# A change to a kernel

A Trainium2 kernel in raw Bass. Each change is traced through the code before it is run; then its result is given, and at the end why.

## The inputs

The reference program's inputs, by name, type and shape:

~~~text
x: float32 [4, 512, 256]
ctx_1024: float32 [4, 512, 256]
g_xattn: float32 [2]
g_ffn: float32 [2]
L0_xattn_wq: float32 [256, 256]
L0_xattn_bq: float32 [256]
L0_xattn_wk: float32 [256, 256]
L0_xattn_bk: float32 [256]
L0_xattn_wv: float32 [256, 256]
L0_xattn_bv: float32 [256]
L0_xattn_wo: float32 [256, 256]
L0_xattn_bo: float32 [256]
L0_xattn_pos_bias: float32 [512, 512]
L0_xattn_gamma: float32 [256]
L0_xattn_beta: float32 [256]
L0_xattn_w1: float32 [256, 1024]
L0_xattn_b1: float32 [1024]
L0_xattn_w2: float32 [1024, 256]
L0_xattn_b2: float32 [256]
L0_ffn_w_router: float32 [8, 256]
L0_ffn_w1_stack: float32 [8, 256, 256]
L0_ffn_w2_stack: float32 [8, 256, 256]
L0_ffn_ws1: float32 [512, 256]
L0_ffn_ws2: float32 [256, 512]
L1_xattn_Wq: float32 [256, 256]
L1_xattn_Wk: float32 [256, 256]
L1_xattn_Wv: float32 [256, 256]
L1_xattn_gru_wih: float32 [768, 256]
L1_xattn_gru_whh: float32 [768, 256]
L1_xattn_gru_bih: float32 [768]
L1_xattn_gru_bhh: float32 [768]
L1_xattn_slot_norm_w: float32 [256]
L1_xattn_input_norm_w: float32 [256]
L1_ffn_router_w: float32 [8, 256]
L1_ffn_gate_w: float32 [8, 256, 512]
L1_ffn_gate_b: float32 [8, 512]
L1_ffn_up_w: float32 [8, 256, 512]
L1_ffn_up_b: float32 [8, 512]
L1_ffn_down_w: float32 [8, 512, 256]
L1_ffn_down_b: float32 [8, 256]
~~~

## The kernel

This version passes the check below. Parts that the changes do not touch are left out, as marked.

~~~python
from contextlib import ExitStack
import numpy as np
import concourse.bass as bass
from concourse import mybir
from concourse.alu_op_type import AluOpType as ALU
P = 128
F32 = mybir.dt.float32
F32R = mybir.dt.float32r
BF16 = mybir.dt.bfloat16
I32 = mybir.dt.int32
U32 = mybir.dt.uint32
ACT = mybir.ActivationFunctionType
AX = mybir.AxisListType.X
B, T, D = 4, 512, 256
TT = T // P
C = D // P
# ... lines 17 to 24 left out
G = 256
CAP = B * T + G
NG = B * T * 2 // G + E
XROWS = E * CAP + 2 * G
ITERS = 3
PAIRS = B // 2
ORDER_A = {
    "pe": "turn0 turn1 qk0 qk1 v0 v1 den0 num0 den1 attn0 num1 attn1 aT0 hid0 aT1 hid1 ffn0 ffn1 "
# ... lines 33 to 56 stand in the diff
COLS = {}
for _name, _n in (("bq", C), ("bk", C), ("bv", C), ("gamma", C), ("beta", C), ("b1", HC), ("w_in", C), ("w_slot", C),
                  ("bih", 3 * C), ("bhh", 3 * C), ("gate_b", E * F2 // P), ("up_b", E * F2 // P)):
    _at = sum(n for _, n in COLS.values())
    COLS[_name] = (_at, _n)
NCOLS = sum(n for _, n in COLS.values())
ROWS = {"bo": 0, "gamma": D, "beta": 2 * D, "b2": 3 * D, "g": 4 * D}
NROWS = 4 * D + 4
def build(nc, x, ctx_in, cols, rows, wq, wk, wv, wo, pos_bias, w1, w2, router1, m1_w1, m1_w2, ws1, ws2,
          Wq, Wk, Wv, wih, whh, router2, gate_w, up_w, down_w, down_b, out):
    top = ExitStack()
    with top:
        def sb(name, shape, dt=F32, where=None):
            return (where or top).enter_context(nc.sbuf_tensor(name, shape, dt))
        sems = {}
        def sem(name):
            if name not in sems:
                sems[name] = top.enter_context(nc.semaphore(name))
            return sems[name]
        x_base = nc.dram_tensor("x_base", (2, B, T, D), F32, kind="Internal").ap()
# ... lines 77 to 97 left out
        dest = [sb(f"dest{m}", [P, B, TT, 2], I32) for m in range(2)]
        share = [sb(f"share{m}", [P, B, TT, 2]) for m in range(2)]
        carry = sb("carry", [P, TT + 1, E])
        expert_of = sb("expert_of", [P, B, TT, 2])
        source = sb("source", [P, B, TT, 2], I32)
        table = [sb(f"table{m}", [1, 64], I32) for m in range(2)]
        tfi = sb("tfi", [P, 2, E], I32)
        two = range(2)
        X = [sb(f"X{h}", [P, TT, D]) for h in two]
        EMB = [sb(f"EMB{h}", [P, TT, D]) for h in two]
        S0 = [sb(f"S0{h}", [P, C, T]) for h in two]
        S1 = [sb(f"S1{h}", [P, TT, D]) for h in two]
        S2 = [sb(f"S2{h}", [P, TT, D]) for h in two]
        HB = [sb(f"HB{h}", [P, HC, T]) for h in two]
        RT = [sb(f"RT{h}", [P, 2, C, T], F32R) for h in two]
        st6 = [sb(f"st6{h}", [P, TT, 6]) for h in two]
        mv = [sb(f"mv{h}", [P, TT, 2]) for h in two]
        ve = [sb(f"ve{h}", [P, TT]) for h in two]
        rstd = [sb(f"rstd{h}", [P, TT]) for h in two]
        kb = [sb(f"kb{h}", [P, 2, C]) for h in two]
        RTM = [sb(f"RTM{h}", [P, 8, TT, E]) for h in two]
        rix = [sb(f"rix{h}", [P, TT, E], U32) for h in two]
        rbf = [sb(f"rbf{h}", [P, 2, TT, E], BF16) for h in two]
        ONCE = {"act": ("tanh_g", "hbq", "w3_hi", "ew", "gt_hi", "hbg"),
                "dve": ("w3_split", "bb", "g1", "be1", "row_max", "wmax", "ewT", "gt_lo", "gbias"),
                "pe": ("ewT_ps", "gt_ps")}
        def once(ins, name):
            who = next(k for k in ONCE if name in ONCE[k])
            ins.then_inc(sem(f"{who}_once"), 1)
        def after(eng, name):
            who = next(k for k in ONCE if name in ONCE[k])
            eng.wait_ge(sem(f"{who}_once"), ONCE[who].index(name) + 1)
# ... lines 130 to 160 left out
        def moe_buffers(m, f):
# ... lines 162 to 167 left out
            w.split = [sb(f"split{m}{i}", [P, 2, w.cols], F32R, st) for i in two]
# ... lines 169 to 175 left out
        part_m[0].close()
        part_a.close()
        part_c = ExitStack()
        VW = sb("VW", [P, 2, C, D], F32R, part_c)
        GT = sb("GT", [P, 2, C, D], F32R, part_c)
        WIH = sb("WIH", [P, 2, C, 3 * D], F32R, part_c)
        WHH = sb("WHH", [P, 2, C, 3 * D], F32R, part_c)
        KK = [sb(f"KK{h}", [P, 2, C, T], F32R, part_c) for h in two]
        HT = [sb(f"HT{h}", [P, C, T], F32, part_c) for h in two]
        HTS = [sb(f"HTS{h}", [P, 2, C, T], F32R, part_c) for h in two]
        VP = [sb(f"VP{h}", [P, TT, D + 4], F32, part_c) for h in two]
        SM = [sb(f"SM{h}", [P, 5, TT], F32, part_c) for h in two]
        gbias = sb("gbias", [P, 3 * C], F32, part_c)
        XN = [sb(f"XN{h}", [P, TT, D], F32, part_c) for h in two]
        SN = [sb(f"SN{h}", [P, TT, D], F32, part_c) for h in two]
        CN = [sb(f"CN{h}", [P, TT, D], F32, part_c) for h in two]
        raw_wih = HB[0][:, 0:3, :].rearrange("p a b -> p (a b)").rearrange("p (c o) -> p c o", c=C)
        raw_wv = HB[0][:, 3, :].rearrange("p (c o) -> p c o", c=C)
        raw_whh = HB[1][:, 0:3, :].rearrange("p a b -> p (a b)").rearrange("p (c o) -> p c o", c=C)
        raw_q = HB[1][:, 3, :].rearrange("p (c o) -> p c o", c=C)
        raw_k = HB[1][:, 4, :].rearrange("p (c o) -> p c o", c=C)
        rows_h = [HB[h][:, 4:8, :].rearrange("p a b -> p (a b)").rearrange("p (k j d) -> p k j d", k=2, d=D) for h in two]
        def gate_slot(h, d, k):
            if d == 0:
                return HB[h][:, 4 + k]
            return (S1[h][:, 0:2].rearrange("p j d -> p (j d)"), S1[h][:, 2:4].rearrange("p j d -> p (j d)"), S0[h][:, 0], S0[h][:, 1])[k]
        part_c.close()
        moe_buffers(1, F2)
        DB = sb("DB", [P, E, D], F32, part_m[1])
        hbg = sb("hbg", [P, E * F2 // P], F32, part_m[1])
        part_m[1].close()
        pairs = [(pair, 2 * pair + h, h) for pair in range(PAIRS) for h in two]
        of_pair = [[(n, h) for p_, n, h in pairs if p_ == pair] for pair in range(PAIRS)]
        def stages_a(engine):
            for pair in range(PAIRS):
# ... lines 211 to 217 stand in the diff
            def one(item, pair, it):
                stage, h = item[:-1], int(item[-1])
                if stage[0] == "+":
                    stage, it = stage[1:], it + 1
                elif stage[0] == ">":
                    stage, pair, it = stage[1:], pair + 1, 0
                elif stage[0] == "!":
                    stage, it = stage[1:], it if it == ITERS - 1 else ITERS
                elif ":" in stage:
                    when, stage = stage.split(":")
                    pair, it = (pair + 1, 0) if (pair, it) == (0, int(when)) else (PAIRS, 0)
                if pair < PAIRS and it < ITERS:
                    yield stage, 2 * pair + h, h % 2, it, (pair * ITERS + it) * 2 + h
            for item in before.split():
                yield from one(item, 0, 0)
            for pair in range(PAIRS):
                for it in range(ITERS):
                    for item in each.split():
                        yield from one(item, pair, it)
                for item in behind.split():
                    yield from one(item, pair, ITERS - 1)
        def slot_count(n, it):
            return n // 2 * (ITERS + 1) + it + 1
        def split_count(n, it):
            return n // 2 * ITERS + it + 1
# ... lines 243 to 252 stand in the diff
            return slice(at, at + P)
        def down_weights(m, w, f):
            at = w.ups * C * w.fc * P + f * D
            return slice(at, at + D)
        def expert_sources(m, e):
            srcs = (m1_w1, m1_w2) if m == 0 else (gate_w, up_w, down_w)
            at = 0
            for src in srcs:
# ... lines 261 to 264 left out
        def bounds(eng, m, e):
            return (eng.value_load(table[m][0:1, e:e + 1], min_val=0, max_val=NG - 1),
                    eng.value_load(table[m][0:1, E + e:E + e + 1], min_val=1, max_val=NG))
# ... lines 268 to 280 left out
        def attention_weights(sp):
            for h in two:
                sp.wait_ge(sem(f"x_out{h}"), 16 * PAIRS)
            for dst, src in ((raw_wv, Wv), (raw_q, Wq), (raw_k, Wk), (raw_wih, wih), (raw_whh, whh)):
                sp.dma_start(dst, src.rearrange("(c p) o -> p c o", p=P)).then_inc(sem("cw_raw"), 16)
        def group_in(sp, m, t):
            r = sp.value_load(table[m][0:1, bass.ds(t + 2 * E, 1)], min_val=0, max_val=XROWS - G)
            sp.dma_start(moe[m].xg[:], routed[m][bass.ds(r, G), :].rearrange("(a p) d -> p a d", p=P)).then_inc(sem(f"m{m}_xg"), 16)
        def first_group_in(sp, m):
            sp.wait_ge(sem(f"m{m}_table"), 1)
            for e in range(E):
                r = sp.value_load(table[m][0:1, 2 * E + 32 + e:2 * E + 33 + e], min_val=0, max_val=XROWS - G)
# ... lines 293 to 295 left out
            for h in two:
                sp.wait_ge(sem(f"scattered{h}"), 16 * 2 * TT * PAIRS * (m + 1))
# ... lines 298 to 316 left out
        def weights_hi(pool, m, e):
            w = moe[m]
            if e >= 2:
                done = pool.value_load(table[m][0:1, e - 1:e], min_val=1, max_val=NG - 1)
# ... lines 321 to 360 left out
        def moe_dve(dve, m):
# ... lines 362 to 367 left out
            for e in range(E):
                lo, hi = bounds(dve, m, e)
                with dve.Fori(lo, hi) as t:
                    for f in range(w.fc):
                        dve.wait_ge(sem(f"m{m}_act"), t * w.fc + f + 1)
                        a = w.act[:, f % 2]
                        if m == 0:
                            dve.scalar_tensor_tensor(out=w.h[:, f], in0=PS[:, f, 0:G], scalar=0.0, in1=a[:, 0],
                                                     op0=ALU.max, op1=ALU.mult).then_inc(sem(f"m{m}_h"), 1)
                        else:
                            dve.scalar_tensor_tensor(out=a[:, 0], in0=a[:, 0], scalar=1.0, in1=a[:, 1],
                                                     op0=ALU.add, op1=ALU.mult).then_inc(sem(f"m{m}_silu"), 1)
                            dve.wait_ge(sem(f"m{m}_silu"), t * w.fc + f + 1)
                            dve.scalar_tensor_tensor(out=w.h[:, f], in0=PS[:, f, G:2 * G], scalar=col("up_b", e * w.fc + f),
                                                     in1=a[:, 0], op0=ALU.add, op1=ALU.mult).then_inc(sem(f"m{m}_h"), 1)
# ... lines 383 to 434 left out
        def table_dve(dve, m, step, chained):
# ... lines 436 to 459 left out
            step(dve.tensor_tensor(tf[:, 6].rearrange("p (t e) -> p t e", e=E), past, tf[:, 1, 0:E].unsqueeze(1).to_broadcast(shape), ALU.mult))
# ... lines 461 to 464 left out
            step(dve.tensor_scalar(tf[:, 5, 0:32], tf[:, 5, 0:32], float(CAP), None, ALU.mult))
            chained()
            step(dve.scalar_tensor_tensor(out=tf[:, 5, 96:128], in0=tf[:, 5, 64:96], scalar=float(G), in1=tf[:, 5, 0:32], op0=ALU.mult, op1=ALU.add))
            chained()
            step(dve.tensor_copy(table[m][:, 2 * E + 32:3 * E + 32], tf[0:1, 7, 0:E]))
            step(dve.tensor_copy(table[m][:, 0:E], tf[0:1, 3, 0:E]))
            step(dve.tensor_copy(table[m][:, E:2 * E], tf[0:1, 2, 0:E]))
            dve.tensor_copy(table[m][:, 2 * E:2 * E + 32], tf[0:1, 5, 96:128]).then_inc(sem(f"m{m}_table"), 1)
            step(dve.scalar_tensor_tensor(out=tf[:, 0, 0:E], in0=tf[:, 3, 0:E], scalar=float(G), in1=ebase[:], op0=ALU.mult, op1=ALU.subtract))
            which = tf[:, 4].rearrange("p (q e) -> p q e", e=E)
            shape = [P, B * TT * 2, E]
# ... lines 476 to 478 left out
            step(dve.tensor_tensor(which, which, tf[:, 0, 0:E].unsqueeze(1).to_broadcast(shape), ALU.mult))
            chained()
            step(dve.tensor_reduce(tf[:, 1, 0:B * TT * 2], which, AX, ALU.add))
            chained()
            dve.tensor_tensor(source[:].rearrange("p n j k -> p (n j k)"), tf[:, 1, 0:B * TT * 2],
# ... lines 484 to 486 left out
        def _(sp):
            sp.dma_start(rowv[:], rows.partition_broadcast(P)).then_inc(sem("const_in"), 16)
            sp.dma_start(colv[:], cols).then_inc(sem("const_in"), 16)
            def load_next(n):
# ... lines 491 to 493 left out
                sp.dma_start(NC[:], ctx_in[n].rearrange("(j p) d -> p j d", p=P)).then_inc(sem("next_in"), 16)
            def load_residual(n, h):
                if n >= 2:
                    sp.wait_ge(sem(f"x_out{h}"), 16 * (n // 2))
                sp.dma_start(X[h][:], x[n].rearrange("(j p) d -> p j d", p=P)).then_inc(sem(f"x_in{h}"), 16)
# ... lines 499 to 504 left out
            sp.dma_start(S2[0][:].rearrange("p j d -> p (j d)").rearrange("p (c o) -> p c o", c=C), ws1.rearrange("(c p) o -> p c o", p=P)).then_inc(sem("w1_in"), 16)
# ... lines 506 to 511 left out
            for m in two:
# ... lines 513 to 516 left out
                sp.dma_start(outputs.rearrange("(k p q) d -> k p q d", k=3, p=P)[k],
                             zeros[:].unsqueeze(1).to_broadcast([P, NG * G // P // 3, D]))\
                  .then_inc(sem("outputs_filled"), 16)
            for n in two:
                load_residual(n, n)
            raw_in(sp, 0, 0)
            for stage, n, h in stages_a("sp"):
                if stage == "in":
# ... lines 525 to 530 stand in the diff
                    if n + 2 < B:
                        load_residual(n + 2, h)
                    if n == 1:
                        raw_in(sp, 0, 1)
            moe_sp(sp, 0, attention_weights)
            for pair in range(PAIRS):
# ... lines 537 to 543 stand in the diff
                    raw_in(sp, 1, 0)
                for n, h in of_pair[pair]:
                    sp.wait_ge(sem("batch_c"), n + 1)
                    sp.dma_start(x_base[1, n].rearrange("(j p) d -> p j d", p=P), X[h][:]).then_inc(sem(f"x_out{h}"), 16)
            for h in two:
                sp.wait_ge(sem(f"x_out{h}"), 16 * 2 * PAIRS)
            sp.dma_start(DB[:], down_b.rearrange("e d -> (e d)").partition_broadcast(P).rearrange("p (e d) -> p e d", d=D)).then_inc(sem("db_in"), 16)
            first_group_in(sp, 1)
            moe_sp(sp, 1, lambda sp: raw_in(sp, 1, 1))
            for pair in range(PAIRS):
                for n, h in of_pair[pair]:
                    if pair:
                        sp.wait_ge(sem(f"x_out{h}"), 16 * (2 * PAIRS + pair))
                    sp.dma_start(X[h][:], x_base[1, n].rearrange("(j p) d -> p j d", p=P)).then_inc(sem(f"x_in{h}"), 16)
                for n, h in of_pair[pair]:
                    sp.wait_ge(sem("combined"), B + n + 1)
                    sp.dma_start(out[n].rearrange("(j p) d -> p j d", p=P), X[h][:]).then_inc(sem(f"x_out{h}"), 16)
            for h in two:
                sp.wait_ge(sem(f"x_out{h}"), 16 * 3 * PAIRS)
        @block.gpsimd
        def _(pool):
# ... lines 565 to 579 left out
            ln = [0]
            def power(h):
                ln[0] += 1
                pool.wait_ge(sem("var_ready"), ln[0])
                pool.tensor_tensor(rstd[h][:], ve[h][:], minus_half[:], ALU.pow).then_inc(sem("rstd_ready"), 1)
            def scatter(m, n, h):
                pool.wait_ge(sem("dest"), m * B + n + 1)
                for j in range(TT):
                    for kk in range(2):
                        pool.indirect_dma_start(out=routed[m], out_offset=bass.IndirectOffsetOnAxis(ap=dest[m][:, n, j, kk:kk + 1], axis=0),
                                                in_=S2[h][:, j], in_offset=None).then_inc(sem(f"scattered{h}"), 16)
            for h in two:
# ... lines 592 to 601 left out
            raw_ws1 = S2[0][:].rearrange("p j d -> p (j d)").rearrange("p (c o) -> p c o", c=C)
            raw_r = [HB[1][:, 7, m * C * E:(m + 1) * C * E].rearrange("p (c o) -> p c o", c=C) for m in two]
            split = [(raw_r[0], rw[0][:], rw[1][:]), (raw_r[1], rw[2][:], rw[3][:]),
                     (raw_w1, W1[:, 0], W1[:, 1]), (raw_ws1, WS1[:, 0], WS1[:, 1])]
            for raw, hi, lo in split:
                pool.tensor_copy(hi, raw).then_inc(sem("pool_c"), 1)
            for k, (raw, hi, lo) in enumerate(split):
                pool.wait_ge(sem("pool_c"), 13 + k + 1)
                pool.tensor_tensor(lo, raw, hi.bitcast(F32), ALU.subtract).then_inc(sem("w1_split"), 1)
            for stage, n, h in stages_a("pool"):
                if stage == "in":
                    power(h)
# ... lines 614 to 620 stand in the diff
                    if n == 0:
                        after(pool, "be1")
                    pool.tensor_tensor(S1[h][:], S2[h][:], tiles(row("gamma")), ALU.mult).then_inc(sem("atok"), 1)
                    pool.wait_ge(sem("atok"), 2 * n + 1)
                    pool.tensor_tensor(S1[h][:], S1[h][:], tiles(bb[:]), ALU.add).then_inc(sem("atok"), 1)
                    pool.wait_ge(sem(f"x_in{h}"), 16 * (n // 2 + 1))
                    pool.tensor_tensor(X[h][:], X[h][:], tiles(be1[:]), ALU.add).then_inc(sem("xbeta"), 1)
                elif stage == "ffn":
# ... lines 629 to 635 left out
            pool.wait_ge(sem("batch_a"), B)
# ... lines 637 to 645 left out
            def all_stored(m):
                pool.wait_ge(sem("source"), m + 1)
                total = pool.value_load(table[m][0:1, 2 * E - 1:2 * E], min_val=1, max_val=NG)
# ... lines 649 to 653 left out
            for stage, n, h, it, q in stages_c("pool"):
                if stage == "gather":
                    if n == 1:
                        after(pool, "gt_ps")
# ... lines 658 to 660 left out
                elif stage in ("slots", "ctx", "ve"):
# ... lines 662 to 671 left out
                elif stage == "scatter":
                    if n == B - 2:
                        pool.wait_ge(sem("batch_c"), B)
# ... lines 675 to 681 left out
            for pair in range(PAIRS):
                for n, h in of_pair[pair]:
                    if pair:
                        pool.wait_ge(sem("combined"), B + n - 1)
                    gather(1, n, h)
        @block.scalar
        def _(act):
            for m in two:
# ... lines 690 to 697 left out
            def turned_hi(m, n, h):
                act.wait_ge(sem("xnT_ps"), m * B + n + 1)
                act.activation(RT[h][:, 0], banks(h, 2), ACT.Copy).then_inc(sem("xnT_hi"), 1)
            def route_exp(m, n, h):
                act.wait_ge(sem("rt_sub"), m * B + n + 1)
                act.activation(RTM[h][:, 1], RTM[h][:, 0], ACT.Exp).then_inc(sem("rt_exp"), 1)
            for stage, n, h in stages_a("act"):
# ... lines 705 to 707 left out
                elif stage == "qk":
                    if n == 0:
                        after(act, "wmax")
# ... lines 711 to 713 left out
                        after(act, "hbq")
                        after(act, "ewT_ps")
# ... lines 716 to 722 left out
                    for c in range(C):
                        ins = act.activation(S0[h][:, c], bank(h, 2 + c), ACT.Exp, bias=kb[h][:, 1, c:c + 1])
# ... lines 725 to 728 left out
                elif stage == "aT":
                    act.wait_ge(sem("aT_ps"), n + 1)
                    for c in range(C):
                        act.activation(RT[h][:, 0, c], bank(h, 2 + c), ACT.Identity, bias=col("beta", c), scale=col("gamma", c))
                        act.activation(S0[h][:, c], bank(h, 2 + c), ACT.Identity, bias=col("beta", c), scale=col("gamma", c))\
# ... lines 734 to 750 left out
            after(act, "gt_ps")
            once(act.activation(GT[:, 0], PS[:, 7, :].rearrange("p (c o) -> p c o", c=C), ACT.Copy), "gt_hi")
            for stage, n, h, it, q in stages_c("act"):
                if stage == "ctxT":
                    act.wait_ge(sem("inT_ps"), B + n + 1)
                    for c in range(C):
                        act.activation(S0[h][:, c], bank(h, c), ACT.Copy, scale=col("w_in", c))
                        ins = act.activation(RT[h][:, 0, c], bank(h, c), ACT.Copy, scale=col("w_in", c))
                    ins.then_inc(sem("inT_hi"), 1)
                elif stage == "slotT":
                    act.wait_ge(sem("aT_ps"), B + n + 1)
                    act.activation(HT[h][:], banks(h, 2), ACT.Copy).then_inc(sem(f"slot_new{h}"), 1)
                    act.activation(HTS[h][:, 0], banks(h, 2), ACT.Copy).then_inc(sem(f"slot_hi{h}"), 1)
                elif stage == "kk":
                    act.wait_ge(sem("kk_ps"), n + 1)
                    act.wait_ge(sem("inT_lo"), B + n + 1)
                    for c in range(C):
                        act.activation(S0[h][:, c], bank(h, c), ACT.Copy, scale=col("w_slot", c))
                        ins = act.activation(KK[h][:, 0, c], bank(h, c), ACT.Copy, scale=col("w_slot", c))
                    ins.then_inc(sem("kk_hi"), 1)
                elif stage == "v":
                    act.wait_ge(sem("v_ps"), B + n + 1)
                    act.activation(EMB[h][:], token_banks(h, 2), ACT.Copy).then_inc(sem("v_out"), 1)
                elif stage == "sq":
# ... lines 775 to 777 left out
                    act.activation(S0[h][:], HT[h][:], ACT.Square).then_inc(sem("slot_sq"), 1)
                elif stage == "sn":
                    act.wait_ge(sem("sn"), q + 1)
                    act.activation(RT[h][:, 0], S0[h][:], ACT.Copy).then_inc(sem("sn_hi"), 1)
                elif stage in ("expA", "expB"):
                    if q == 0:
                        act.wait_ge(sem("cw_lo"), 3)
                    for j in (0, 1) if stage == "expA" else (2, 3):
                        act.wait_ge(sem("smax"), TT * q + j + 1)
                        act.activation(HB[h][:, j], bank(h, j), ACT.Exp, bias=SM[h][:, 1, j:j + 1], scale=1.0 / 16,
                                       accum_out=SM[h][:, 2, j:j + 1]).then_inc(sem("sexp"), 1)
# ... lines 789 to 818 left out
            after(act, "hbg")
            moe_act(act, 1)
        @block.vector
        def _(dve):
            k = [0]
            def step(ins):
                k[0] += 1
                ins.then_inc(sem("dve_step"), 1)
            def chained():
                dve.wait_ge(sem("dve_step"), k[0])
            ln = [0]
            def normalise(h, src, dst, eps, final):
                for j in range(TT):
                    ins = dve.bn_stats(st6[h][:, j], src[:, j])
                step(ins)
                chained()
                for j in range(TT):
                    ins = dve.bn_aggr(mv[h][:, j], st6[h][:, j])
                step(ins)
                chained()
                dve.tensor_scalar(ve[h][:], mv[h][:, :, 1], eps, None, ALU.add).then_inc(sem("var_ready"), 1)
                ln[0] += 1
                dve.wait_ge(sem("rstd_ready"), ln[0])
                for j in range(TT):
                    ins = dve.tensor_scalar(dst[:, j], src[:, j], mv[h][:, j, 0:1], rstd[h][:, j:j + 1], ALU.subtract, ALU.mult)
# ... lines 844 to 846 left out
            def choose(m, n, h, eps, gate):
                R = RTM[h]
                lg = bank(h, 0)[:, 0:TT * E].rearrange("p (j e) -> p j e", e=E)
                q = m * B + n
# ... lines 851 to 859 left out
                step(dve.tensor_tensor(R[:, 1], R[:, 1], R[:, 7, :, 2:3].to_broadcast([P, TT, E]), ALU.mult))
# ... lines 861 to 887 left out
                step(dve.tensor_scalar(R[:, 7, :, 6], R[:, 7, :, 5], tanh_g[:, gate:gate + 1], None, ALU.mult))
                chained()
                step(dve.tensor_tensor(share[m][:, n], R[:, 2, :, 0:2], R[:, 7, :, 6:7].to_broadcast([P, TT, 2]), ALU.mult))
                dve.wait_ge(sem("chosen"), q + 1)
                step(dve.tensor_copy(carry[:, 0], carry[:, TT]))
            def place(m, n, h):
                R = RTM[h]
                q = m * B + n
# ... lines 896 to 899 left out
                for kk in range(2):
                    step(dve.tensor_tensor(R[:, 4 + kk], R[:, 4 + kk], R[:, 0], ALU.mult))
# ... lines 902 to 905 left out
            def turned_lo(m, n, h):
                dve.wait_ge(sem("xnT_hi"), m * B + n + 1)
                lo_part(h, banks(h, 2), "xnT_lo")
            def embed(n, h):
# ... lines 910 to 913 left out
                normalise(h, NX, S1[h], 1e-5, step)
                chained()
                dve.tensor_tensor(EMB[h][:], S1[h][:], NC[:], ALU.add).then_inc(sem("emb"), 1)
            dve.wait_ge(sem("pool_c"), 11)
            for h in two:
                embed(h, h)
            after(dve, "w3_hi")
            once(dve.tensor_tensor(W3[:, 1].rearrange("p w c o -> p w (c o)"), HB[1][:, 0:3, :],
                                   W3[:, 0].rearrange("p w c o -> p w (c o)").bitcast(F32), ALU.subtract), "w3_split")
            after(dve, "tanh_g")
# ... lines 924 to 929 stand in the diff
                elif stage == "turn":
                    dve.wait_ge(sem("inT_hi"), n + 1)
                    lo_part(h, banks(h, 0), "inT_lo")
                elif stage == "qk":
                    if n == 0:
                        dve.wait_ge(sem("pool_c"), 13)
                        once(dve.tensor_reduce(wmax[:], HB[0][:, 0:TT, :], AX, ALU.max), "row_max")
                        after(dve, "row_max")
                        once(dve.tensor_scalar(wmax[:], wmax[:], -1.0, None, ALU.mult), "wmax")
                        after(dve, "ewT_ps")
# ... lines 940 to 947 left out
                    step(dve.tensor_scalar(HB[h][:, 6:8], HB[h][:, 6:8], 0.5, 0.5, ALU.mult, ALU.add))
                elif stage == "v":
                    dve.wait_ge(sem("v_ps"), n + 1)
                    dve.wait_ge(sem("ek"), n + 1)
                    dve.tensor_tensor(HB[h][:, 2:4], HB[h][:, 0:2], banks(h, 0), ALU.mult).then_inc(sem("ekv"), 1)
                elif stage == "den":
                    dve.wait_ge(sem("den_ps"), n + 1)
                    step(dve.reciprocal(S0[h][:], banks(h, 2)))
                elif stage == "num":
                    dve.wait_ge(sem("num_ps"), n + 1)
                    chained()
                    step(dve.tensor_tensor(S0[h][:], banks(h, 0), S0[h][:], ALU.mult))
                    chained()
                    for c in range(C):
                        ins = dve.scalar_tensor_tensor(out=HB[h][:, 4 + c], in0=S0[h][:, c], scalar=col("bv", c),
                                                       in1=HB[h][:, 6 + c], op0=ALU.add, op1=ALU.mult)
                    ins.then_inc(sem("yT"), 1)
                elif stage == "attn":
                    dve.wait_ge(sem("attn_ps"), n + 1)
                    dve.wait_ge(sem("embo"), n + 1)
                    step(dve.tensor_tensor(S1[h][:], token_banks(h, 0), EMB[h][:], ALU.add))
# ... lines 969 to 971 left out
                    else:
                        dve.wait_ge(sem(f"scattered{h}"), 16 * 2 * TT * (n // 2))
                    normalise(h, S1[h], S2[h], 1e-5, lambda ins: ins.then_inc(sem("r_norm"), 1))
                elif stage == "aT":
                    for c in range(C):
                        dve.wait_ge(sem("aT"), C * n + c + 1)
                        dve.tensor_tensor(RT[h][:, 1, c], S0[h][:, c], RT[h][:, 0, c].bitcast(F32), ALU.subtract).then_inc(sem("aT_lo"), 1)
# ... lines 979 to 982 left out
                elif stage == "ffn":
                    dve.wait_ge(sem("ffn_ps"), n + 1)
                    dve.wait_ge(sem("atok"), 2 * n + 2)
                    step(dve.tensor_tensor(S2[h][:], token_banks(h, 0), S1[h][:], ALU.add))
                    chained()
                    normalise(h, S2[h], S1[h], 1e-5, step)
                    chained()
                    dve.wait_ge(sem("xbeta"), n + 1)
                    step(dve.tensor_tensor(S1[h][:], S1[h][:], tiles(g1[:]), ALU.mult))
                    chained()
                    step(dve.tensor_tensor(X[h][:], X[h][:], S1[h][:], ALU.add))
                    chained()
                    normalise(h, X[h], S2[h], 1e-5, lambda ins: ins.then_inc(sem("xn"), 1))
                elif stage == "xnT":
                    turned_lo(0, n, h)
                elif stage == "logits":
                    choose(0, n, h, 0.0, 2)
                elif stage == "rank":
# ... lines 1001 to 1006 stand in the diff
                                             scalar=tanh_g[:, 2:3],
                                             in1=X[h][:].rearrange("p j d -> p (j d)"), op0=ALU.mult, op1=ALU.add)\
                       .then_inc(sem("batch_a"), 1)
            dve.wait_ge(sem("m0_table"), 1)
            moe_dve(dve, 0)
            def combine(m, n, h):
                x_t = residual(n, h) if m == 0 else X[h]
# ... lines 1014 to 1020 stand in the diff
                        ins = dve.scalar_tensor_tensor(out=x_t[:, j], in0=rows_h[h][:, kk, j], scalar=share[m][:, n, j, kk:kk + 1],
                                                       in1=x_t[:, j], op0=ALU.mult, op1=ALU.add)
                        if kk == 1 and j == TT - 1:
                            ins.then_inc(sem("combined"), 1)
                        elif j == TT - 1:
                            step(ins)
                            chained()
            after(dve, "gt_hi")
            once(dve.tensor_tensor(GT[:, 1], PS[:, 7, :].rearrange("p (c o) -> p c o", c=C), GT[:, 0].bitcast(F32), ALU.subtract), "gt_lo")
            step(dve.tensor_tensor(gbias[:, 0:4], col("bih", 0, 4), col("bhh", 0, 4), ALU.add))
            chained()
            step(dve.tensor_scalar(gbias[:, 0:4], gbias[:, 0:4], 0.5, None, ALU.mult))
            once(dve.tensor_scalar(gbias[:, 4:6], col("bhh", 4, 2), 0.5, None, ALU.mult), "gbias")
            for stage, n, h, it, q in stages_c("dve"):
                if stage == "combine":
# ... lines 1036 to 1065 stand in the diff
                elif stage == "slotT":
                    dve.wait_ge(sem(f"slot_hi{h}"), split_count(n, 0))
                    dve.tensor_tensor(HTS[h][:, 1], banks(h, 2), HTS[h][:, 0].bitcast(F32), ALU.subtract).then_inc(sem(f"slot_lo{h}"), 1)
                elif stage == "kk":
                    dve.wait_ge(sem("kk_hi"), n + 1)
                    dve.tensor_tensor(KK[h][:, 1], S0[h][:], KK[h][:, 0].bitcast(F32), ALU.subtract).then_inc(sem("kk_lo"), 1)
                elif stage == "ve":
                    dve.wait_ge(sem("ss_ps"), q + 1)
                    dve.tensor_scalar(ve[h][:], bank(h, 0)[:, 0:TT], 1.0 / D, 1e-6, ALU.mult, ALU.add).then_inc(sem("var_ready"), 1)
                    ln[0] += 1
                    dve.wait_ge(sem("rstd_ready"), ln[0])
                    for j in range(TT):
                        ins = dve.tensor_scalar(S1[h][:].rearrange("p j d -> p (j d)")[:, j * P:(j + 1) * P], ident[:], rstd[h][:, j:j + 1], None, ALU.mult)
                    ins.then_inc(sem("diag"), 1)
                elif stage == "sn":
                    dve.wait_ge(sem("rsb_ps"), q + 1)
                    dve.tensor_tensor(S0[h][:], HT[h][:], bank(h, 1).unsqueeze(1).to_broadcast([P, C, T]), ALU.mult).then_inc(sem("sn"), 1)
                elif stage == "snlo":
                    dve.wait_ge(sem("sn_hi"), q + 1)
                    dve.tensor_tensor(RT[h][:, 1], S0[h][:], RT[h][:, 0].bitcast(F32), ALU.subtract).then_inc(sem("sn_lo"), 1)
                elif stage in ("maxA", "maxB"):
                    for j in (0, 1) if stage == "maxA" else (2, 3):
                        dve.wait_ge(sem("score_ps"), TT * q + j + 1)
                        step(dve.tensor_reduce(SM[h][:, 0, j:j + 1], bank(h, j), AX, ALU.max))
                        chained()
                        dve.tensor_scalar(SM[h][:, 1, j:j + 1], SM[h][:, 0, j:j + 1], -1.0 / 16, None, ALU.mult).then_inc(sem("smax"), 1)
                elif stage == "vp":
                    dve.wait_ge(sem("sexp"), TT * (q + 1))
                    if it == 0:
                        dve.wait_ge(sem("v_out"), n + 1)
                    step(dve.reciprocal(SM[h][:, 3], SM[h][:, 2]))
                    chained()
                    dve.tensor_copy(VP[h][:, :, D:D + 1], SM[h][:, 3].unsqueeze(2))
                    for j in range(TT):
                        ins = dve.tensor_scalar(VP[h][:, j, 0:D], EMB[h][:, j], SM[h][:, 3, j:j + 1], None, ALU.mult)
                    ins.then_inc(sem("vp"), 1)
                elif stage == "upd":
                    dve.wait_ge(sem("upd_ps"), q + 1)
                    if n >= 2 and it == 0:
                        dve.wait_ge(sem(f"scattered{h}"), 16 * 2 * TT * (PAIRS + 1))
                    step(dve.tensor_scalar(SM[h][:, 0], banks(h, 0, TT)[:, :, D], 1e-6, None, ALU.add))
                    chained()
                    step(dve.reciprocal(SM[h][:, 4], SM[h][:, 0]))
                    chained()
                    for j in range(TT):
                        ins = dve.tensor_scalar(S2[h][:, j], bank(h, j)[:, 0:D], SM[h][:, 4, j:j + 1], None, ALU.mult)
# ... lines 1112 to 1115 left out
                elif stage in ("ga", "gb"):
                    d = "ab".index(stage[1])
                    dve.wait_ge(sem("r_out"), C * q + d + 1)
                    step(dve.scalar_tensor_tensor(out=gate_slot(h, d, 3), in0=gate_slot(h, d, 0), scalar=1.0, in1=gate_slot(h, d, 1), op0=ALU.add, op1=ALU.mult))
# ... lines 1120 to 1122 left out
                elif stage in ("za", "zb"):
# ... lines 1124 to 1126 left out
                    step(dve.scalar_tensor_tensor(out=gate_slot(h, d, 1), in0=gate_slot(h, d, 2), scalar=1.0, in1=gate_slot(h, d, 0), op0=ALU.add, op1=ALU.mult))
                    chained()
                    ins = dve.scalar_tensor_tensor(out=HT[h][:, d], in0=gate_slot(h, d, 1), scalar=0.5, in1=gate_slot(h, d, 3), op0=ALU.mult, op1=ALU.add)
                    if stage == "zb":
                        ins.then_inc(sem(f"slot_new{h}"), 1)
                elif stage == "lo":
                    dve.wait_ge(sem(f"slot_hi{h}"), split_count(n, it))
                    dve.tensor_tensor(HTS[h][:, 1], HT[h][:], HTS[h][:, 0].bitcast(F32), ALU.subtract).then_inc(sem(f"slot_lo{h}"), 1)
                elif stage == "final":
                    dve.wait_ge(sem("final_ps"), n + 1)
                    if n >= 2:
                        dve.wait_ge(sem(f"x_out{h}"), 16 * (PAIRS + 1))
                    step(dve.scalar_tensor_tensor(out=X[h][:].rearrange("p j d -> p (j d)"), in0=banks(h, 0).rearrange("p b t -> p (b t)"),
                                                  scalar=tanh_g[:, 1:2], in1=residual(n, h)[:].rearrange("p j d -> p (j d)"), op0=ALU.mult, op1=ALU.add))
                    chained()
                    normalise(h, X[h], S2[h], 1e-5, lambda ins: ins.then_inc(sem("batch_c"), 1))
# ... lines 1143 to 1152 left out
            for pair in range(PAIRS):
                for n, h in of_pair[pair]:
                    combine(1, n, h)
        @block.tensor
        def _(pe):
# ... lines 1158 to 1162 left out
            def parts(t, *at):
                return tuple(t[(slice(None), i) + at] for i in two)
            def turn_xn(m, n, h, ready):
                pe.wait_ge(sem(ready), n + 1)
                turn(h, 2, S2[h], "xnT_ps")
            def logits(m, n, h):
                pe.wait_ge(sem("xnT_lo"), m * B + n + 1)
# ... lines 1170 to 1174 left out
            def ranks(m, n, h):
                pe.wait_ge(sem("chosen"), m * B + n + 1)
# ... lines 1177 to 1180 left out
            for stage, n, h in stages_a("pe"):
# ... lines 1182 to 1186 left out
                elif stage == "qk":
                    if n == 0:
                        after(pe, "w3_split")
                    if n == 1:
                        after(pe, "ewT")
# ... lines 1192 to 1200 left out
                    if n == 0:
                        after(pe, "ew")
# ... lines 1203 to 1207 left out
                elif stage == "v":
# ... lines 1209 to 1215 left out
                    for j in range(TT):
                        for c in range(C):
                            ins = pe.transpose(token_banks(h, 2)[:, j, c * P:(c + 1) * P], S0[h][:, c, j * P:(j + 1) * P], ident[:])
                    ins.then_inc(sem("ek_ps"), 1)
                elif stage in ("den", "num"):
                    pe.wait_ge(sem("ek" if stage == "den" else "ekv"), n + 1)
                    if n == 0:
                        after(pe, "ewT")
# ... lines 1224 to 1229 left out
                elif stage == "attn":
# ... lines 1231 to 1237 left out
                elif stage == "aT":
                    pe.wait_ge(sem("r_norm"), n + 1)
                    turn(h, 2, S2[h], "aT_ps")
                elif stage == "hid":
                    pe.wait_ge(sem("aT_lo"), C * (n + 1))
# ... lines 1243 to 1268 left out
                elif stage == "table":
# ... lines 1270 to 1274 left out
                            ins = pe.matmul(token_banks(h, 2)[:, j], HB[h][:, f, j * P:(j + 1) * P], WS2[:, f], start=f == 0, stop=f == SC - 1)
                    ins.then_inc(sem("shared_ps"), 1)
            pe.wait_ge(sem("m0_table"), 1)
            moe_pe(pe, 0)
            pe.wait_ge(sem("cw_raw"), 80)
            for c in range(C):
                for o in range(C):
                    ins = pe.matmul(PS[:, 7, c * D:(c + 1) * D], raw_k[:, o, c * P:(c + 1) * P], raw_q[:, o], start=o == 0, stop=o == C - 1)
# ... lines 1283 to 1291 stand in the diff
                elif stage == "ctxT":
                    if n >= 2:
                        pe.wait_ge(sem("dest"), B + n - 1)
                    pe.wait_ge(sem("pn"), n + 1)
                    turn(h, 0, context_in(n, h)[1], "inT_ps")
                elif stage == "kk":
                    after(pe, "gt_lo")
                    pe.wait_ge(sem("inT_lo"), B + n + 1)
                    for c in range(C):
                        for c2 in range(C):
                            ins = product(pe, bank(h, c), parts(GT, c2, slice(c * P, (c + 1) * P)), parts(RT[h], c2), c2 == 0, c2 == C - 1)
# ... lines 1303 to 1309 stand in the diff
                    ins.then_inc(sem("v_ps"), 1)
                elif stage == "ss":
                    pe.wait_ge(sem("slot_sq"), q + 1)
                    for j in range(TT):
                        for c in range(C):
                            ins = pe.matmul(bank(h, 0)[:, j:j + 1], S0[h][:, c, j * P:(j + 1) * P], ones[:, 0:1], start=c == 0, stop=c == C - 1)
                    ins.then_inc(sem("ss_ps"), 1)
                elif stage == "rsb":
                    pe.wait_ge(sem("diag"), q + 1)
                    pe.matmul(bank(h, 1), ones[:], S1[h][:].rearrange("p j d -> p (j d)")[:, 0:T], start=True, stop=True).then_inc(sem("rsb_ps"), 1)
                elif stage in ("scoreA", "scoreB"):
                    pe.wait_ge(sem("sn_lo"), q + 1)
                    if it == 0:
                        pe.wait_ge(sem("v_out"), n + 1)
# ... lines 1324 to 1333 left out
                elif stage == "uT":
                    pe.wait_ge(sem("upd"), q + 1)
                    turn(h, 0, S2[h], "uT_ps")
                elif stage in ("ha", "hb", "ra", "rb", "na", "nb", "za", "zb"):
                    d = "ab".index(stage[1])
                    if stage == "ha":
                        if q == 0:
                            pe.wait_ge(sem("cw_lo"), 3)
                            after(pe, "gbias")
                        pe.wait_ge(sem("uT_lo"), q + 1)
                        pe.wait_ge(sem(f"slot_lo{h}"), split_count(n, it))
# ... lines 1345 to 1370 left out
def lay_out(inputs):
# ... lines 1372 to 1380 left out
    return {
        "x": a["x"], "ctx_in": a["ctx_1024"],
# ... lines 1383 to 1393 left out
def program(nc, arrays):
    aps = {name: nc.dram_tensor(name, v.shape, mybir.dt.from_np(v.dtype), kind="ExternalInput").ap()
           for name, v in arrays.items()}
    build(nc, out=nc.dram_tensor("out", (B, T, D), F32, kind="ExternalOutput").ap(), **aps)
# ... lines 1398 to 1405 left out
~~~

## The check

Each version is built for the chip and then run in the instruction-level simulator with its race detector on. The run must end, and the outputs must be finite and agree with the reference within bounds. A version can fail by a data race, a semaphore race, a deadlock, NaN or inf, wrong values, a read of memory that it has not written, or a refusal by the build. The simulator fills memory that was never written with NaN and refuses most reads of bytes that still belong to an earlier tile.

## Change 1, to the kernel above

~~~diff
--- before.py
+++ after.py
@@ -33,24 +33,24 @@
           "xnT0 logits0 up0 xnT1 logits1 rank0 up1 rank1 table1 down0 down1",
     "act": "turn0 turn1 qk0 qk1 v0 v1 aT0 hid0 aT1 hid1 xnT0 up0 xnT1 logits0 logits1 up1",
     "dve": "turn0 turn1 qk0 qk1 v0 v1 den0 num0 den1 attn0 num1 aT0 attn1 hid0 aT1 hid1 ffn0 xnT0 ffn1 "
-           "xnT1 logits0 rank0 logits1 rank1 in0 table1 down0 in1 down1",
-    "pool": "turn0 turn1 attn0 attn1 aT0 aT1 ffn0 ffn1 in0 down0 in1 down1",
+           "xnT1 logits0 rank0 logits1 rank1 in0 table1 ctx0 down0 in1 ctx1 down1",
+    "pool": "turn0 turn1 attn0 attn1 aT0 aT1 ffn0 ffn1 in0 down0 in1 down1 ctx0 ctx1",
     "sp": "in0 in1 down0 down1",
 }
 ORDER_C = {
-    "pe": ("slotT0 ctxT0 slotT1 ctxT1 kk0 v0 kk1 v1 ss0 rsb0",
-           "scoreA0 scoreB0 ss1 rsb1 upd0 scoreA1 uT0 scoreB1 ha0 ra0 na0 za0 upd1 hb0 rb0 uT1 nb0 zb0 "
+    "pe": ("ctxT0 ctxT1 kk0 v0 kk1 v1 slotT0 slotT1 ss0 rsb0",
+           "scoreA0 ss1 scoreB0 rsb1 upd0 scoreA1 uT0 scoreB1 ha0 ra0 na0 za0 upd1 hb0 rb0 uT1 nb0 zb0 "
            "ha1 ra1 na1 +ss0 za1 !final0 hb1 +rsb0 rb1 nb1 zb1 !xnT0",
            "logits0 final1 rank0 xnT1 >slotT0 logits1 >ctxT0 rank1 >kk0 >slotT1 >v0 >ctxT1 >kk1 >ss0 >v1 >rsb0"),
-    "act": ("ctxT0 slotT0 ctxT1 slotT1 kk0 v0 sq0 kk1 v1 sq1 sn0",
+    "act": ("ctxT0 ctxT1 kk0 v0 kk1 v1 slotT0 sq0 slotT1 sq1 sn0",
             "expA0 expB0 sn1 expA1 uT0 expB1 ha0 ra0 na0 za0 hb0 rb0 uT1 nb0 zb0 "
             "ha1 +sq0 ra1 na1 za1 hb1 +sn0 rb1 nb1 zb1 +sq1 +hi0 +hi1 !xnT0",
             "exp0 xnT1 >slotT0 exp1 >ctxT0 >kk0 >slotT1 >v0 >sq0 >ctxT1 >kk1 >v1 >sq1 >sn0"),
-    "dve": ("combine0 slots0 ctx0 combine1 slots1 ctx1 ctxT0 slotT0 ctxT1 slotT1 kk0 ve0 kk1 sn0 snlo0",
-            "maxA0 maxB0 ve1 vp0 sn1 snlo1 upd0 maxA1 uT0 maxB1 0:combine0 0:combine1 vp1 1:ctx0 2:ctx1 "
+    "dve": ("ctxT0 ctxT1 kk0 kk1 combine0 slots0 slotT0 combine1 slots1 ve0 slotT1 sn0 snlo0",
+            "maxA0 ve1 maxB0 vp0 sn1 snlo1 upd0 maxA1 uT0 maxB1 0:combine0 0:combine1 vp1 1:ctx0 2:ctx1 "
             "ga0 za0 1:slots0 2:slots1 upd1 gb0 uT1 zb0 ga1 +ve0 za1 !final0 +sn0 +snlo0 gb1 zb1 +lo0 +lo1 !xnT0",
             "final1 choose0 place0 xnT1 >slotT0 choose1 place1 >ctxT0 >kk0 >slotT1 >ctxT1 >ve0 >kk1 >sn0 >snlo0"),
-    "pool": ("gather0 gather1 slots0 ctx0 slots1 ctx1 weights0 >gather0 >gather1 ve0",
+    "pool": ("gather0 gather1 slots0 slots1 ve0 weights0 >gather0 >gather1",
              "ve1 1:ctx0 2:ctx1 ha0 1:slots0 2:slots1 hb0 +ve0 ha1 !final0 hb1",
              "final1 scatter0 scatter1 >ve0"),
 }
@@ -211,7 +211,7 @@
                 for item in ORDER_A[engine].split():
                     stage, h = item[:-1], int(item[-1])
                     n = 2 * (pair + (stage == "in")) + h
-                    if n < B and (stage != "table" or n == B - 1):
+                    if n < B and (stage not in ("table", "ctx") or pair == PAIRS - 1):
                         yield stage, n, h
         def stages_c(engine):
             before, each, behind = ORDER_C[engine]
@@ -243,10 +243,10 @@
         def residual(n, h):
             return X[h] if n < 2 else XN[h]
         def slots_in(n, h):
-            return S1[h] if n < 2 else SN[h]
+            return S2[h] if n < 2 else SN[h]
         def context_in(n, h):
             if n < 2:
-                return S0[h][:].rearrange("p c t -> p (c t)").rearrange("p (j d) -> p j d", d=D), S2[h]
+                return S0[h][:].rearrange("p c t -> p (c t)").rearrange("p (j d) -> p j d", d=D), S1[h]
             return CN[h][:], CN[h]
         def up_weights(m, w, u, c, f):
             at = (u * C + c) * w.fc * P + f * P
@@ -525,6 +525,9 @@
                     load_next(n)
                 elif stage == "down":
                     if n == PAIRS * 2 - 2:
+                        for k in two:
+                            sp.wait_ge(sem("aT_lo"), C * (n + k + 1))
+                            sp.dma_start(context_in(k, k)[0], ctx_in[k].rearrange("(j p) d -> p j d", p=P)).then_inc(sem("context_in"), 16)
                         first_group_in(sp, 0)
                     sp.wait_ge(sem("batch_a"), n + 1)
                     sp.dma_start(x_base[0, n].rearrange("(j p) d -> p j d", p=P), X[h][:]).then_inc(sem(f"x_out{h}"), 16)
@@ -537,7 +540,8 @@
                 for n, h in of_pair[pair]:
                     loaded = sem(f"x_in{h}" if pair == 0 else f"second_in{h}")
                     sp.dma_start(residual(n, h)[:], x_base[0, n].rearrange("(j p) d -> p j d", p=P)).then_inc(loaded, 16)
-                    sp.dma_start(context_in(n, h)[0], ctx_in[n].rearrange("(j p) d -> p j d", p=P)).then_inc(loaded, 16)
+                    if pair:
+                        sp.dma_start(context_in(n, h)[0], ctx_in[n].rearrange("(j p) d -> p j d", p=P)).then_inc(loaded, 16)
             for pair in range(PAIRS):
                 if pair == PAIRS - 1:
                     sp.wait_ge(sem("batch_c"), B)
@@ -614,7 +618,7 @@
                 elif stage == "turn":
                     pool.wait_ge(sem("inT_ps"), n + 1)
                     pool.tensor_tensor(EMB[h][:], EMB[h][:], tiles(row("bo")), ALU.add).then_inc(sem("embo"), 1)
-                elif stage == "attn":
+                elif stage in ("attn", "ctx"):
                     power(h)
                 elif stage == "aT":
                     pool.wait_ge(sem("r_norm"), n + 1)
@@ -924,6 +928,26 @@
             once(dve.tensor_tensor(bb[:], row("beta"), row("b2"), ALU.add), "bb")
             once(dve.tensor_scalar(g1[:], row("gamma"), tanh_g[:, 0:1], None, ALU.mult), "g1")
             once(dve.tensor_scalar(be1[:], row("beta"), tanh_g[:, 0:1], None, ALU.mult), "be1")
+            def context(n, h):
+                ctx_t, to = context_in(n, h)
+                dve.wait_ge(sem("context_in") if n < 2 else sem(f"second_in{h}"), 32)
+                for j in range(TT):
+                    ins = dve.bn_stats(st6[h][:, j], ctx_t[:, j])
+                step(ins)
+                chained()
+                for j in range(TT):
+                    ins = dve.bn_aggr(mv[h][:, j], st6[h][:, j])
+                step(ins)
+                chained()
+                step(dve.tensor_tensor(SM[h][:, 0], mv[h][:, :, 0], mv[h][:, :, 0], ALU.mult))
+                chained()
+                dve.scalar_tensor_tensor(out=ve[h][:], in0=mv[h][:, :, 1], scalar=1e-6, in1=SM[h][:, 0], op0=ALU.add, op1=ALU.add)\
+                   .then_inc(sem("var_ready"), 1)
+                ln[0] += 1
+                dve.wait_ge(sem("rstd_ready"), ln[0])
+                for j in range(TT):
+                    ins = dve.tensor_scalar(to[:, j], ctx_t[:, j], rstd[h][:, j:j + 1], None, ALU.mult)
+                ins.then_inc(sem("pn"), 1)
             for stage, n, h in stages_a("dve"):
                 if stage == "in":
                     embed(n, h)
@@ -1001,6 +1025,8 @@
                     place(0, n, h)
                 elif stage == "table":
                     table_dve(dve, 0, step, chained)
+                elif stage == "ctx":
+                    context(h, h)
                 elif stage == "down":
                     dve.wait_ge(sem("shared_ps"), n + 1)
                     dve.scalar_tensor_tensor(out=X[h][:].rearrange("p j d -> p (j d)"), in0=banks(h, 2).rearrange("p b t -> p (b t)"),
@@ -1014,7 +1040,7 @@
                 if m == 0 and n >= 2:
                     dve.wait_ge(sem(f"second_in{h}"), 32)
                 else:
-                    dve.wait_ge(sem(f"x_in{h}"), 16 * PAIRS + 32 + (m and 16 * (n // 2 + 1)))
+                    dve.wait_ge(sem(f"x_in{h}"), 16 * (PAIRS + 1) + (m and 16 * (n // 2 + 1)))
                 dve.wait_ge(sem(f"rows{h}"), 16 * 2 * TT * (m * PAIRS + n // 2 + 1))
                 for kk in range(2):
                     for j in range(TT):
@@ -1036,30 +1062,11 @@
                     combine(0, n, h)
                 elif stage == "slots":
                     dve.wait_ge(sem("combined"), n + 1)
+                    if n < 2:
+                        dve.wait_ge(sem(f"scattered{h}"), 16 * 2 * TT * PAIRS)
                     normalise(h, residual(n, h), slots_in(n, h), 1e-5, lambda ins: ins.then_inc(sem("slot0"), 1))
                 elif stage == "ctx":
-                    ctx_t, to = context_in(n, h)
-                    if n < 2:
-                        dve.wait_ge(sem("slot0"), n + 1)
-                    else:
-                        dve.wait_ge(sem(f"second_in{h}"), 32)
-                    for j in range(TT):
-                        ins = dve.bn_stats(st6[h][:, j], ctx_t[:, j])
-                    step(ins)
-                    chained()
-                    for j in range(TT):
-                        ins = dve.bn_aggr(mv[h][:, j], st6[h][:, j])
-                    step(ins)
-                    chained()
-                    step(dve.tensor_tensor(SM[h][:, 0], mv[h][:, :, 0], mv[h][:, :, 0], ALU.mult))
-                    chained()
-                    dve.scalar_tensor_tensor(out=ve[h][:], in0=mv[h][:, :, 1], scalar=1e-6, in1=SM[h][:, 0], op0=ALU.add, op1=ALU.add)\
-                       .then_inc(sem("var_ready"), 1)
-                    ln[0] += 1
-                    dve.wait_ge(sem("rstd_ready"), ln[0])
-                    for j in range(TT):
-                        ins = dve.tensor_scalar(to[:, j], ctx_t[:, j], rstd[h][:, j:j + 1], None, ALU.mult)
-                    ins.then_inc(sem("pn"), 1)
+                    context(n, h)
                 elif stage == "ctxT":
                     dve.wait_ge(sem("inT_hi"), B + n + 1)
                     dve.tensor_tensor(RT[h][:, 1], S0[h][:], RT[h][:, 0].bitcast(F32), ALU.subtract).then_inc(sem("inT_lo"), 1)
@@ -1283,9 +1290,9 @@
             once(ins, "gt_ps")
             for stage, n, h, it, q in stages_c("pe"):
                 if stage == "slotT":
-                    if n == 1:
-                        after(pe, "gt_lo")
-                    if n >= 2:
+                    if n < 2:
+                        pe.wait_ge(sem("v_out"), n + 1)
+                    else:
                         pe.wait_ge(sem("xnT_lo"), B + n - 1)
                     pe.wait_ge(sem("slot0"), n + 1)
                     turn(h, 2, slots_in(n, h), "aT_ps")
@@ -1303,7 +1310,8 @@
                     ins.then_inc(sem("kk_ps"), 1)
                 elif stage == "v":
                     pe.wait_ge(sem("cw_lo"), 1)
-                    pe.wait_ge(sem(f"slot_lo{h}"), split_count(n, 0))
+                    if n >= 2:
+                        pe.wait_ge(sem(f"slot_lo{h}"), split_count(n, 0))
                     for j in range(TT):
                         for c in range(C):
                             ins = product(pe, token_banks(h, 2)[:, j], parts(RT[h], c, slice(j * P, (j + 1) * P)), parts(VW, c), c == 0, c == C - 1)
~~~

### Trace

1. The diff, in order.
- ORDER_A: DVE gains `ctx0`/`ctx1` before `down0`/`down1`; pool gains them at the end.
- ORDER_C: the first pair's order changes on all engines. PE starts with `ctxT0 ctxT1`, DVE does the same, and `ss1`/`ve1` move.
- `stages_a`: `ctx` is yielded only for the last pair.
- `slots_in`, `context_in`: for n < 2, S1 and S2 swap.
- SP: context loads into S0 under the new `context_in`, inside the last `down0`; the later load is kept only for pair 1.
- Pool: `ctx` calls `power`.
- DVE: `context` is hoisted, using st6, mv, ve, SM, S0 and S1; combine's `x_in` count changes; `slots` gains a `scattered` wait.
- PE: `slotT` waits on `v_out` for n < 2 and loses `gt_lo`; `v` drops `slot_lo` for n < 2.

2. Stage expansion. `stages_a` on pair 0 skips `ctx`. On pair 1, `ctx0` yields n=2,h=0 and `ctx1` yields n=3,h=1. DVE calls `context(h, h)`, so `context_in(0,0)` and `context_in(1,1)`. `pn` becomes 1, then 2. Phase C yields 1:ctx0 and 2:ctx1 for the second pair, giving 3 and 4. PE's `pn >= n+1` matches.

3. `context_in` counts. SP's `down0` with n=2 runs the k loop and issues two DMAs of 16, total 32. Both contexts wait for 32, which is the full sum, so a partial completion mix cannot satisfy it.

4. Is S0 free for that DMA? SP waits `aT_lo >= C*(n+k+1)`, which is 6 and then 8. DVE posts two per batch, in order 0, 1, 2, 3. Six covers batch 2 (h=0) and eight covers batch 3 (h=1). The last printed phase A reader of S0 is DVE's `aT`. PE's `v` transposes and ACT's write of S0 come before it. Closed on the printed lines.

5. Can phase A deadlock? DVE `ctx0` waits for `rstd_ready`, so pool must pass `down0 down1` first. `scatter` waits `dest`, posted by `place` in `rank`, earlier than `ctx` on DVE. Pool's other `down` lines are left out, but its `batch_a` wait stands after the loop. SP reaches the context loads before its own `batch_a` wait for n=2. `first_group_in` needs the table and scatters, both available. `power` order in the last pair is ctx0, ctx1 on both sides, after ffn. No cycle is visible.

6. `x_in` counts. Phase A gives 2 loads, 32. Phase C pair 0 now gives one load, so 48 = `16 * (PAIRS + 1)`. For m=1, n=0 the total is 64 and the wait is 48+16. Correct.

7. S1 and S2. `to` = S1 is written after `ffn`, whose readers of S1 are DVE itself with `chained()` between. Pool's last S1 use is covered by `atok`. PE's `ctxT` reads S1 under `pn`. The first later S1 writer is `ve` (diag), behind `ss_ps`, which PE posts after `ctxT`. `slots` writes S2 after `scattered >= 16*8*2`, both scatters of that h. `upd` overwrites S2 behind `upd_ps`, after `slotT`. Closed.

8. `v` without `slot_lo` for n < 2: it writes banks 2,3 (h=0) or 6,7 (h=1). Bank 7 holds the GT product, read by ACT and DVE. `kk0` performs `after(pe, "gt_lo")` before `v`. `slotT` then rewrites the same banks after `v_out`, ACT's read. Closed.

9. SM. The moved line is `step(dve.tensor_tensor(SM[h][:, 0], ...))`. SM belongs to `part_c`, which opens after `part_m[0].close()` and `part_a.close()`, so it reuses addresses of phase A and of expert layer 0. Offset from the stack's base: VW 4096, GT 4096, WIH 12288, WHH 12288, KK 16384, HT 8192, HTS 16384, VP 8320, total 82048 bytes; SM0 and SM1 take 80 bytes each. Before the change the first SM write came after `moe_dve(dve, 0)`. Now it comes before it, between `table1` and `down0`. Who owns the bytes from 82048 on then? Part a holds weights, for instance W1 and W3. `part_m[0]` lies above it with raw, split and token buffers. `raw_in(sp, 0, 0)` fills raw weights early in phase A, pool splits them, and `first_group_in` loads `xg` after `m0_table`, which is posted just before `ctx0`, and after its `scattered{h}` waits. The top level already carries about 88 KiB in X, EMB, S0, S1, S2, HB and RT, and part_c needs about 104 KiB, so the region is tight. The exact owner is in left-out lines. No printed wait in `context` orders the SM write against DMA, PE, ACT or pool use of those earlier tenants: its waits are `context_in`, `dve_step` and `rstd_ready`. The suspicion stays open and strong.

10. PE's first `ctxT`. It waits only `pn >= 1`, now posted in phase A, and writes banks 0,1 (h=0), then 4,5 (h=1). Previously `slotT0` came first and waited `slot0`, and `pn` came after `slot0`; both lay behind `moe_dve` in DVE order and behind the combine, hence behind every layer 0 PSUM read. What orders the transposes now? `cw_raw >= 80` comes from SP and the GT matmuls touch only bank 7; neither names the last group's readers. The up banks `PS[:, f]` are covered through `m0_h`, if the down matmuls wait on it. The banks of the down output and their evacuation are left out. If they lie in 0, 1, 4 or 5, no printed wait orders the last evacuation before the transpose. The Trainium skill's PSUM page says two engines on one bank and quadrant need a semaphore, and the chip does not arbitrate.

11. ACT's `ctxT` writes S0 behind `inT_ps`, which follows `pn`, so `context`'s reads of S0 are finished. RT[h] is rewritten after the layer 0 stages; its last phase A readers lie earlier in PE order. Phase C power order is slots0, slots1, ve0 on both pool and DVE, then `ve1`. It matches.

12. Weighing. Counts, buffer swaps and queue orders hold. On the printed lines, two early accesses lost the ordering that their old place gave them: the SM write into memory shared with phase A and layer 0, and PE's transposes into banks 0,1,4,5 right after layer 0. Both could be met as unordered accesses; wrong weights would be the second form of the SM case. The owners are unseen, so a pass remains possible. The forecast is a data race, SM's bytes first.

Verdict before the run: it fails with a data race (chance of passing: 38 in 100).

### Result

The version read memory that it had not written, or went out of bounds.

~~~text
RuntimeError: Attempt to read data for sbuf tensor split01 (id: 78) accessed memory that's potentially conflicting with
  - SM0 (line 70, 
~~~

## Trying a fix

Step 9 found it: `context`, now in phase A, touches `SM0` where `split01` lives; the message is cut after `SM0`. The mean square needs top-level scratch; `ve[h]` is already free there. If step 10's ordering is lost too, it is the same slip, so `ctxT` needs `gt_lo`.

~~~diff
--- before.py
+++ after.py
@@ -940,7 +940,7 @@
                 step(ins)
                 chained()
-                step(dve.tensor_tensor(SM[h][:, 0], mv[h][:, :, 0], mv[h][:, :, 0], ALU.mult))
-                chained()
-                dve.scalar_tensor_tensor(out=ve[h][:], in0=mv[h][:, :, 1], scalar=1e-6, in1=SM[h][:, 0], op0=ALU.add, op1=ALU.add)\
+                step(dve.tensor_tensor(ve[h][:], mv[h][:, :, 0], mv[h][:, :, 0], ALU.mult))
+                chained()
+                dve.scalar_tensor_tensor(out=ve[h][:], in0=mv[h][:, :, 1], scalar=1e-6, in1=ve[h][:], op0=ALU.add, op1=ALU.add)\
                    .then_inc(sem("var_ready"), 1)
                 ln[0] += 1
@@ -1298,4 +1298,6 @@
                     turn(h, 2, slots_in(n, h), "aT_ps")
                 elif stage == "ctxT":
+                    if n == 0:
+                        after(pe, "gt_lo")
                     if n >= 2:
                         pe.wait_ge(sem("dest"), B + n - 1)
~~~

`ve[h]` is top-level, and DVE has waited for `rstd_ready`, so the pool's earlier read is over; `var_ready` still follows the final value. `gt_lo` follows `moe_dve` and, through `gt_hi`, `moe_act`, and it waits on nothing from `ctxT`, so no cycle arises. No count or space total changes. The remaining risk is another early access in left-out lines, such as an expert buffer under `KK` or the pool's `weights0`. A pass is likelier than not. Chance of passing: 77 in 100.

The patched version passed the check.

The run confirms that the printed check accepts both hunks together; the patched version was not run on a chip. Moving the mean square into `ve[h]` cures the reported fault. "so `ctxT` needs `gt_lo`" is a guess at left-out lines: no run tested that hunk alone, so the need is not proven. It adds order and gives up the overlap of the first transposes with the `gt_hi` and `gt_lo` work.

## Why change 1 failed

The deciding rule, one owner per live byte, comes from the code's stack allocation and the message: bytes of `part_c` are free for its tiles only once the earlier tenants have been used for the last time. In the passing kernel `context` stood in phase C, behind `slot0`, hence behind `combined` and the gathered `rows{h}`. A chip has no ownership check; in the order that the message implies, a later read of `split01` would return bytes overwritten through `SM0`, so it would be harmed (not run). The instruction that makes that read is not printed.

The trace in hindsight. Step 9 reached the cause and its sizes recount correctly. It named the split buffers among the earlier tenants and left the exact owner open, since the lines that would fix it are left out.

The false step is 12, which turned this into "a data race, SM's bytes first". It assumed the race detector would speak first. The check's own text says the simulator "refuses most reads of bytes that still belong to an earlier tile". A tile still to be read, overwritten through another tile's name, meets that refusal at most reads of the overwritten bytes unless a race is reported first, so a refused read, and not only a data race, had to be expected.

Step 10's suspicion, PE's `ctxT` transposes after layer 0, is not decided by the two runs shown. The printed part of the failing message names only the SBUF conflict, and the patched version added the `gt_lo` wait before those transposes, so its pass does not show whether they would have been met as unordered without it.

To carry over. When a stage moves earlier across the close of an allocation scope, list every scratch tile it writes, not only its inputs and outputs, and check that each one's bytes are free at the new time. A read of the overwritten tile can be refused as an ownership conflict before any race is reported.
